# A change to a kernel

A Trainium2 kernel in raw Bass. Each change is traced through the code before it is run; then its result is given, and at the end why.

## The inputs

From the reference program:

~~~python
kernel_name = 'mk_conv_preact_d2_conv_nchw512_r2_ba38c7'
~~~

The reference program's inputs, by name, type and shape:

~~~text
x: float32 [4, 256, 32, 32]
L0_conv_ln_w: float32 [256]
L0_conv_ln_b: float32 [256]
L0_conv_q_w: float32 [256, 256]
L0_conv_k_w: float32 [256, 256]
L0_conv_v_w: float32 [256, 256]
L0_conv_o_w: float32 [256, 256]
L0_conv_W1: float32 [8, 32, 32]
L0_conv_b1: float32 [8, 1, 32]
L0_conv_ttt_ln_w: float32 [8, 32]
L0_conv_ttt_ln_b: float32 [8, 32]
L0_conv_lr_w: float32 [8, 1, 256]
L0_conv_lr_b: float32 [8, 1, 1]
L0_conv_tok_idx_delta: float32 [16]
L0_conv_post_w: float32 [256]
L0_conv_post_b: float32 [256]
L1_conv_W: float32 [256, 281]
L1_conv_bias: float32 [256]
~~~

## The kernel

This version passes the check below. Parts that the changes do not touch are left out, as marked.

~~~python
from contextlib import ExitStack
import numpy as np
import concourse.bass as bass
from concourse import mybir
F32 = mybir.dt.float32
ALU = mybir.AluOpType
ACT = mybir.ActivationFunctionType
AX = mybir.AxisListType
ds = bass.ds
P = 128
B, C, H, W_ = 4, 256, 32, 32
N = H * W_
NT = B * N
J = C // P
NH, HD, CS = 8, 32, 16
NC = N // CS
E = 2
BLK = 512
NBLK = NT // BLK
PER = N // BLK
GROUP = 8
KS = 5
S = KS * KS
PAD = KS // 2
RB = 4
NRB = H // RB
XW = W_ + 2 * PAD
# ... lines 28 to 30 left out
PARAM = dict(ln_w=J, ln_b=J, post_w=J, post_b=J, conv_b=J, g=E, bb=E, g_row=HD, b1_row=HD,
             delta=CS, lr_b=1, w1=J * HD)
def columns(widths):
    at, out = 0, {}
# ... lines 35 to 38 left out
CONST_AT, NCONST = columns(CONST)
PARAM_AT, NPARAM = columns(PARAM)
def build(nc, x, out, wq, wk, wv, wo, wlr, wx, ws, params, consts, rope):
    ctx = ExitStack()
    with ctx:
        def sb(name, shape):
            return ctx.enter_context(nc.sbuf_tensor(name, shape, F32))
        def sem(name):
            return ctx.enter_context(nc.semaphore(name))
        X = sb("X", [P, J, NT])
        KP = sb("KP", [P, J, NT])
        QP = sb("QP", [P, J, NT])
        TK = sb("TK", [P, J, 2, NT])
        TT, KN = TK[:, :, 0, :], TK[:, :, 1, :]
# ... lines 53 to 56 left out
        work = sb("work", [P, 7712])
        def pcol(name, i=0, n=1, rows=P):
            at = PARAM_AT[name][0] + i
            return par[0:rows, at:at + n]
# ... lines 61 to 65 left out
        gn_a, gn_c = scol(B * J), scol(B * J)
# ... lines 67 to 101 left out
        PS = ctx.enter_context(nc.psum_tensor("PS", [P, 8, BLK], F32))
# ... lines 103 to 106 left out
        def ccol(name, i=0, n=None, rows=P):
            at, w = CONST_AT[name]
# ... lines 109 to 169 left out
        carve = Carve()
# ... lines 171 to 248 left out
        def layer_norm(tag, src, sq, sd, eps, w, b, scale, spread_bank, ready=None, sums=None, at=None):
# ... lines 250 to 262 left out
                nc.gpsimd.tensor_tensor(sums[0], tile(i, 0), tile(i, 1), ALU.add).then_inc(q["add"], 1)
# ... lines 264 to 316 left out
            def pe_widen(pe, i, first):
# ... lines 318 to 322 left out
                for g in range(4):
# ... lines 324 to 326 left out
                    else:
                        rows = slice(HD * g, HD * g + HD)
# ... lines 329 to 331 left out
            def dve_scale(dve, i):
                dve.wait_ge(q["wide"], i + 1)
                for j in range(J):
# ... lines 335 to 337 left out
                    else:
                        quarters = tile(i, j).rearrange("p (g n) -> p g n", g=4)
                        nc.vector.tensor_tensor(quarters, quarters, PS[:, spread_bank:spread_bank + 4, 0:P],
                                                ALU.mult).then_inc(q["xh"], 1)
            def act_affine(act, i):
                for j in range(J):
                    act.wait_ge(s_k0, 2)
                    act.wait_ge(q["xh"], i * J + j + 1)
                    nc.scalar.activation(tile(i, j), tile(i, j), ACT.Identity, scale=pcol(w, j),
                                         bias=pcol(b, j)).then_inc(q["xn"], 1)
# ... lines 348 to 357 left out
        s_sp, s_qperm = sem("gn_spread"), sem("qperm")
        with nc.Block() as block:
            q1, xt, act_a, pe_mean, dve_center, act_square, pe_var, act_sd, dve_invert, pe_widen, dve_scale, \
                act_affine, pool_sum, pool_sum_squares = \
                layer_norm("ln1", X, sq, sd, eps5, "ln_w", "ln_b",
                           lambda act, i, j: nc.scalar.activation(
                               X[:, j, ds(i * BLK, BLK)], X[:, j, ds(i * BLK, BLK)], ACT.Identity,
                               scale=ga8[:, 0, j, ds(i, 1)], bias=ga8[:, 1, j, ds(i, 1)]),
                           1, sums=(sum_x, sum_sq))
            s_proj, s_kc, s_ksw, s_ksin, s_rope, s_tt, s_lr, s_kperm, s_ttf, s_tr, s_sig, s_spread, s_lrh = (
                sem(n) for n in ("proj", "kc", "ksw", "ksin", "rope", "tt", "lr", "kperm", "ttf", "lr_tr", "sig",
# ... lines 369 to 375 left out
            def _(sp):
                def permute(i, first):
                    if not first:
                        sp.wait_ge(s_kperm, i * 128)
                    sp.wait_ge(s_rope, i * 2 * J + J)
                    for k in range(J):
                        for a2 in range(2):
                            for e in range(E):
                                a = 2 * k + a2
                                r = 2 * HD * a2 + HD * e
                                sp.dma_start(KN[HD * a:HD * a + HD, e, ds(i * BLK, BLK)],
                                             KP[r:r + HD, k, ds(i * BLK, BLK)]).then_inc(s_kperm, 16)
# ... lines 388 to 390 left out
                sp.wait_ge(s_kperm, NBLK * 128)
                sp.wait_ge(s_sp2, 16)
            @block.tensor
            def _(pe):
                pe.wait_ge(s_w, 64)
                def proj(i, m, first):
# ... lines 397 to 407 left out
                    for j in range(J):
                        mm = nc.tensor.matmul(PS[:, 2 + m, :], lhs(j), xt(i, j), start=(j == 0), stop=(j == J - 1))
                    mm.then_inc(s_proj, 1)
                def rates(i):
                    pe.wait_ge(s_ksw, value(pe, i * (2 * J) + 1))
                    for j in range(J):
                        for g in range(4):
                            mm = nc.tensor.matmul(PS[HD * g:HD * g + HD, 2, 0:P], wl[:, j, :],
                                                  xt(i, j)[:, g * P:(g + 1) * P], start=(j == 0),
                                                  stop=(j == J - 1), skip_group_check=True)
                    mm.then_inc(s_proj, 1)
                def body(i, first):
                    if has(i, 2):
                        pe_mean(pe, i + 2, False)
                    if has(i, 1):
                        pe_var(pe, i + 1, False)
                    pe.wait_ge(q1["xn"], i * J + J)
                    for m in range(2 * J):
                        if m == J and has(i, 1):
                            pe_widen(pe, i + 1, False)
                        proj(i, m, first)
                    rates(i)
                    for m in range(2 * J, 3 * J):
                        proj(i, m, first)
# ... lines 432 to 446 left out
                for n in range(8):
                    for e in range(E):
                        for a in range(4):
                            mm = nc.tensor.matmul(
# ... lines 451 to 454 left out
                mm.then_inc(s_spread, 1)
            @block.vector
            def _(dve):
                def rope_in(i, m, first):
# ... lines 459 to 463 left out
                    nc.vector.tensor_tensor(kc[:, t, :], PS[:, 2 + m, :], cosT[:, h], ALU.mult).then_inc(s_kc, 1)
                    nc.vector.stream_shuffle(ksw[:, t, :], PS[:, 2 + m, :], swap).then_inc(s_ksw, 1)
                def finish_target(i):
                    dve.wait_ge(s_kperm, i * 128 + 128)
                    for j in range(J):
                        dve.wait_ge(s_tt, i * J + j + 1)
                        nc.vector.scalar_tensor_tensor(TT[:, j, ds(i * BLK, BLK)], KN[:, j, ds(i * BLK, BLK)],
                                                       pcol("g", j), TT[:, j, ds(i * BLK, BLK)],
                                                       ALU.mult, ALU.add).then_inc(s_ttf, 1)
                def body(i, first):
                    if has(i, 2):
                        dve_center(dve, i + 2)
                    if has(i, 1):
                        dve_invert(dve, i + 1)
                    for m in range(2 * J):
                        rope_in(i, m, first)
                        if m == J - 1 and has(i, 1):
                            dve_scale(dve, i + 1)
                    if not first:
                        finish_target(i - 1)
# ... lines 484 to 504 left out
            def _(pool):
                def rope_out(i, m):
# ... lines 507 to 509 left out
                    done = value(pool, i * (2 * J) + (m + 1))
                    pool.wait_ge(s_rt, 32)
                    pool.wait_ge(s_ksw, done)
                    nc.gpsimd.tensor_tensor(ksw[:, t, :], ksw[:, t, :], sinT[:, h], ALU.mult).then_inc(s_ksin, 1)
                    pool.wait_ge(s_rt, 32)
                    pool.wait_ge(s_ksin, done)
                    nc.gpsimd.tensor_tensor(dst, ksw[:, t, :], kc[:, t, :], ALU.add).then_inc(s_rope, 1)
                def body(i):
                    if has(i, 3):
                        pool_sum(pool, i + 3, False)
                    if has(i, 2):
                        pool_sum_squares(pool, i + 2, False)
                    for m in range(2 * J):
                        rope_out(i, m)
# ... lines 524 to 534 left out
            def _(act):
                def v_out(i, j):
                    act.wait_ge(s_proj, i * NPJ + 2 * J + j + 2)
                    nc.scalar.activation(TT[:, j, ds(i * BLK, BLK)], PS[:, 2 + 2 * J + j, :], ACT.Identity,
                                         scale=neg_g[:, j:j + 1], bias=bbg[:, j:j + 1]).then_inc(s_tt, 1)
# ... lines 540 to 543 left out
                def body(i):
                    if has(i, 1):
                        act_sd(act, i + 1, False)
                    if has(i, 3):
                        act_a(act, i + 3)
                    if has(i, 2):
                        act_square(act, i + 2, False)
                    if has(i, 1):
                        act_affine(act, i + 1)
                    lr_out(i)
                    for j in range(J):
                        v_out(i, j)
# ... lines 556 to 563 left out
                body(0)
                with act.Fori(1, NBLK - 3) as i:
                    body(i)
                for i in range(NBLK - 3, NBLK):
                    body(i)
# ... lines 569 to 574 left out
        carve = Carve()
        KT2 = [carve(J * B, E, CS) for _ in range(2)]
        QT2 = [carve(J * B, E, CS) for _ in range(2)]
        R = [carve(J, B, HD + 2 * CS) for _ in range(2)]
        TKH = [carve(2, B, HD) for _ in range(2)]
        KHX = [carve(B, E, HD) for _ in range(2)]
        S1 = [carve(B * 2, CS) for _ in range(2)]
        AM = [carve(B, 2, E, CS) for _ in range(2)]
        Bs = [carve(B, HD) for _ in range(2)]
        Z1, ZC, PZ, TS, SQ, YL, YC, WX = (carve(B, HD) for _ in range(8))
        YY = carve(2, B, HD)
        GL = [carve(B, HD) for _ in range(2)]
        ZQ = [carve(B, HD) for _ in range(2)]
        SQQ, ZN, ZT = (carve(B, HD) for _ in range(3))
        ss, sz, ssq, sd1 = (carve(B) for _ in range(4))
        vq = [carve(2 * B) for _ in range(2)]
        var1, sdq = [v[:, 0:B] for v in vq], [v[:, B:2 * B] for v in vq]
        lead = carve(2, B)
        sums, cc = carve(2 * B), carve(2, B)
        def bc(v, n=HD):
            return v.unsqueeze(2).broadcast_to([P, v.shape[1], n])
# ... lines 596 to 601 stand in the diff
        s_w2 = sem("w2")
        s_pre, s_wo, s_o, s_oc, s_x1, s_st2 = (sem(n) for n in ("pre", "wo", "o", "oc", "x1", "stats2"))
        ORDER = [i * PER + h for h in range(PER) for i in range(B)]
        s_xr = [sem(f"xr{b}") for b in range(B)]
        def gain(act, i, j):
            return nc.scalar.activation(blk_of(TT[:, j, :], ORDER[i]), blk_of(TT[:, j, :], ORDER[i]), ACT.Identity,
                                        scale=pcol("g", j), bias=pcol("bb", j))
        q2, ot, act_a, pe_mean, dve_center, act_square, pe_var, act_sd, dve_invert, pe_widen, \
            dve_scale, act_affine, _, _ = \
            layer_norm("ln2", TT, sq, sd, eps6, "post_w", "post_b", gain,
                       4, ready=s_pre, at=ORDER)
        with nc.Block() as block:
            names = ("init wcopy bcopy kt2 qt2 qr kr tkh khx base qbase corr s1 am z p sq ss sz zc v sd r ts y yp m u u2 "
                     "yl c w yc gl upd attn zq sqq ssq sdq rq zn zt ot").split()
            q = {n: sem(f"scan_{n}") for n in names}
            def chunk(t, c):
                return t.rearrange("p j (b n) -> p (j b) n", b=B)[:, :, ds(c * CS, CS)]
            def past(c, n):
                return c >= n if isinstance(c, int) else n <= 4
            def run_chunks(eng, body):
                for c in range(4):
                    body(c, c % 2)
                with eng.Fori(2, NC // 2 - 2) as pair:
                    c = pair * 2
                    body(c, 0)
                    body(c + 1, 1)
                for c in range(NC - 4, NC):
                    body(c, c % 2)
# ... lines 630 to 633 left out
            def _(pe):
# ... lines 635 to 641 left out
                def base(n, p, ready, state):
# ... lines 643 to 645 left out
                    pe.wait_ge(q["kr"], min(n + 1, NC - 1) if isinstance(n, int) else ready)
                    pe.wait_ge(q["wcopy"], state)
                    for b in range(B):
                        for k in range(J):
                            for a2 in range(2):
                                r, a = 2 * HD * a2, 2 * k + a2
                                mm = nc.tensor.matmul(
# ... lines 653 to 656 left out
                    mm.then_inc(q["base"], 1)
                def grads(width, bank, p, part):
                    for b in range(B):
                        for a in range(4):
                            mm = nc.tensor.matmul(PS[HD * a:HD * a + HD, bank, b * width:b * width + HD],
# ... lines 662 to 666 left out
                def update(p):
# ... lines 668 to 674 left out
                    for a in range(4):
                        rows = slice(HD * a, HD * a + HD)
                        mm = nc.tensor.matmul(PS[rows, BB, 0:B * HD], ones_blk[rows, rows],
                                              GL[p][rows, :, :].rearrange("p b d -> p (b d)"),
                                              start=False, stop=True, skip_group_check=True)
                    mm.then_inc(q["upd"], 1)
                def body(c, p):
                    o = 1 - p
                    done, now, nxt = value(pe, c), value(pe, c + 1), value(pe, c + 2)
                    before = value(pe, c - 1) if past(c, 2) else None
                    if past(c, 1):
                        pe.wait_ge(q["init"], 1)
                        pe.wait_ge(q["gl"], done)
                        pe.wait_ge(q["am"], done)
                        pe.wait_ge(q["s1"], now)
                        grads(ZW, ZB[p], o, 1).then_inc(q["corr"], 1)
                        pe.wait_ge(q["init"], 1)
                        pe.wait_ge(q["khx"], done)
                        pe.wait_ge(q["bcopy"], done)
                        update(o)
                        grads(HD, QB[o], o, 0).then_inc(q["attn"], 1)
                    else:
                        base(0, 0, 1, 1)
                    if not is_last(c):
                        base(c + 1, o, nxt, now)
                    pe.wait_ge(q["init"], 1)
                    pe.wait_ge(q["qt2"], now)
                    pe.wait_ge(q["wcopy"], now)
                    if past(c, 2):
                        pe.wait_ge(q["zq"], before)
                    for b in range(B):
                        for k in range(J):
                            for a2 in range(2):
                                r, a = 2 * HD * a2, 2 * k + a2
                                mm = nc.tensor.matmul(
                                    PS[HD * a:HD * a + HD, QB[p], b * HD:b * HD + HD],
                                    QT2[p][r:r + 64, k * B + b, :, :].rearrange("p e t -> p (e t)"),
                                    R[o][r:r + 64, k, b, 0:HD], start=(b == 0), stop=False,
                                    skip_group_check=True)
                    mm.then_inc(q["qbase"], 1)
# ... lines 715 to 719 left out
                def project(i, first):
# ... lines 721 to 725 left out
                    for m in range(J):
# ... lines 727 to 730 left out
                        for j in range(J):
                            mm = nc.tensor.matmul(PS[:, 2 + m, :], wsm[:, j, m * P:(m + 1) * P], ot(i, j),
                                                  start=(j == 0), stop=(j == J - 1))
                        mm.then_inc(s_o, 1)
# ... lines 735 to 742 left out
            def _(dve):
# ... lines 744 to 750 left out
                def out_rows(c, p):
# ... lines 752 to 754 left out
                    nc.vector.tensor_tensor(ZQ[p], PS[:, QB[p], 0:B * HD].rearrange("p (b d) -> p b d", b=B),
                                            Bs[p], ALU.add).then_inc(q["zq"], 1)
                def out_var(c):
                    dve.wait_ge(q["sqq"], c + 1)
                    nc.vector.tensor_reduce(ssq, SQQ, AX.X, ALU.add).then_inc(q["ssq"], 1)
# ... lines 760 to 767 left out
                def body(c, p):
# ... lines 769 to 779 left out
                    nc.vector.tensor_reduce(sz, Z1, AX.X, ALU.add).then_inc(q["sz"], 1)
                    dve.wait_ge(q["sq"], c + 1)
                    nc.vector.tensor_reduce(ss, SQ, AX.X, ALU.add).then_inc(q["ss"], 1)
# ... lines 783 to 791 left out
                    nc.vector.tensor_tensor(TS, TKH[p][:, 0, :, :], bc(sd1), ALU.mult).then_inc(q["ts"], 1)
# ... lines 793 to 800 left out
                    nc.vector.tensor_tensor(YY[:, 0, :, :], PZ, TS, ALU.add).then_inc(q["y"], 1)
                    dve.wait_ge(q["y"], c + 1)
                    dve.wait_ge(q["zc"], c + 1)
                    nc.vector.tensor_tensor(YY[:, 1, :, :], YY[:, 0, :, :], ZC, ALU.mult).then_inc(q["yp"], 1)
# ... lines 805 to 809 left out
                    nc.vector.scalar_tensor_tensor(
                        cc.rearrange("p s b -> p (s b)"), sums, -1.0 / HD,
                        lead.rearrange("p s b -> p (s b)"), ALU.mult, ALU.mult).then_inc(q["c"], 1)
                    dve.wait_ge(q["c"], c + 1)
                    nc.vector.tensor_tensor(WX, ZC, bc(cc[:, 1, :]), ALU.mult).then_inc(q["w"], 1)
                    dve.wait_ge(q["yl"], c + 1)
                    nc.vector.tensor_tensor(YC, YL, bc(cc[:, 0, :]), ALU.add).then_inc(q["yc"], 1)
                    dve.wait_ge(q["w"], c + 1)
                    dve.wait_ge(q["yc"], c + 1)
                    nc.vector.tensor_tensor(GL[p], WX, YC, ALU.add).then_inc(q["gl"], 1)
# ... lines 820 to 844 left out
                def statistics(i):
                    for m in range(J):
                        dve.wait_ge(s_x1, i * J + m + 1)
                        nc.vector.bn_stats(
                            stat.rearrange("p (k s) -> p k s", s=6)[:, ORDER[i] * J + m, :],
                            blk_of(KN[:, m, :], ORDER[i])).then_inc(s_st2, 1)
# ... lines 851 to 863 left out
            def _(pool):
                def blocks(c, p):
                    if past(c, 2):
                        pool.wait_ge(q["base"], c - 1)
                    nc.gpsimd.tensor_tensor(
                        KT2[p], chunk(KP, c).unsqueeze(2).broadcast_to([P, J * B, E, CS]),
                        ccol("emask_k").unsqueeze(1).unsqueeze(3).broadcast_to([P, J * B, E, CS]),
                        ALU.mult).then_inc(q["kt2"], 1)
                def queries(c, p):
                    if past(c, 2):
                        pool.wait_ge(q["base"], c - 1)
                    nc.gpsimd.tensor_copy(R[p].rearrange("p k b n -> p (k b) n")[:, :, HD:HD + CS],
                                          chunk(QP, c)).then_inc(q["qr"], 1)
                def masks(c, p):
# ... lines 878 to 880 left out
                    nc.gpsimd.tensor_tensor(
                        AM[p].rearrange("p b s e t -> p (b s) e t"),
                        S1[p].unsqueeze(2).broadcast_to([P, 2 * B, E, CS]),
                        mask2.rearrange("p (k e t) -> p k e t", e=E, t=CS), ALU.mult).then_inc(q["am"], 1)
                def out_norm(c, p):
                    if past(c, 1):
                        pool.wait_ge(q["zt"], c + 0)
                    nc.gpsimd.tensor_tensor(ZN, ZQ[p], bc(sdq[1 - p]), ALU.mult).then_inc(q["zn"], 1)
                def body(c, p):
                    if past(c, 1) and not is_last(c):
                        pool.wait_ge(q["p"], c + 1)
                        blocks(c + 1, 1 - p)
                    pool.wait_ge(q["r"], c + 1)
                    nc.gpsimd.tensor_tensor(lead[:, 0, :], var1[p], lrh[:, ds(c, 1), :].squeeze(1), ALU.mult
                                            ).then_inc(q["u"], 1)
                    pool.wait_ge(q["u"], c + 1)
                    nc.gpsimd.tensor_tensor(lead[:, 1, :], var1[p], lead[:, 0, :], ALU.mult).then_inc(q["u2"], 1)
                    pool.wait_ge(q["y"], c + 1)
                    nc.gpsimd.tensor_tensor(YL, YY[:, 0, :, :], bc(lead[:, 0, :]), ALU.mult).then_inc(q["yl"], 1)
                    if c == PRE_AT:
                        pre(0)
                    pool.wait_ge(q["gl"], c + 1)
                    if past(c, 3):
                        out_norm(c - 3, 1 - p)
                    if not is_last(c):
                        masks(c + 1, 1 - p)
                    if not near_end(c):
                        queries(c + 2, p)
# ... lines 909 to 912 left out
                def pre(i):
                    for j in range(J):
                        pool.wait_ge(q2["in"], i * J + j + 1)
                        pool.wait_ge(s_qperm, 16 * 2 * J * E)
                        nc.gpsimd.tensor_tensor(blk_of(TT[:, j, :], ORDER[i]), blk_of(TT[:, j, :], ORDER[i]),
                                                blk_of(X[:, j, :], ORDER[i]), ALU.add).then_inc(s_pre, 1)
                def residual(i):
                    pool.wait_ge(s_xr[ORDER[i] // PER], 16)
                    for m in range(J):
                        pool.wait_ge(s_oc, i * J + m + 1)
                        nc.gpsimd.tensor_tensor(blk_of(KN[:, m, :], ORDER[i]), blk_of(X[:, m, :], ORDER[i]),
                                                blk_of(KN[:, m, :], ORDER[i]), ALU.add).then_inc(s_x1, 1)
                for c in range(NC):
                    body(c, c % 2)
                for c in (NC - 3, NC - 2, NC - 1):
                    pool.wait_ge(q["rq"], c - NC + 4)
                    out_norm(c, c % 2)
                    if c == NC - 3:
# ... lines 931 to 939 stand in the diff
            def _(act):
                wb = PS[:, WB:WB + J, 0:B * HD].rearrange("p k (b d) -> p k b d", b=B)
                def state_w(p):
                    for k in range(J):
                        w = nc.scalar.activation(R[p][:, k, :, 0:HD], wb[:, k, :, :], ACT.Copy)
                    return w
                def state_b(p):
                    nc.scalar.activation(Bs[p], PS[:, BB, 0:B * HD].rearrange("p (b d) -> p b d", b=B),
                                         ACT.Copy).then_inc(q["bcopy"], 1)
                def khx(c, p):
                    act.wait_ge(q["tkh"], c + 1)
                    for e in range(E):
                        kx = nc.scalar.activation(KHX[p][:, :, e, :], TKH[p][:, 1, :, :], ACT.Copy,
                                                  scale=upd_mask[:, e:e + 1])
                    kx.then_inc(q["khx"], 1)
                def next_k(c, p):
                    if past(c, 2):
                        act.wait_ge(q["base"], c - 1)
                    nc.scalar.activation(R[p].rearrange("p k b n -> p (k b) n")[:, :, HD + CS:ZW],
                                         chunk(KP, c + 1), ACT.Copy).then_inc(q["kr"], 1)
                def qt2(c, p):
                    if past(c, 2):
                        act.wait_ge(q["qbase"], c - 1)
                    for e in range(E):
                        a = nc.scalar.activation(QT2[p][:, :, e, :], chunk(QP, c), ACT.Copy,
                                                 scale=ccol("emask_k", e, 1))
                    a.then_inc(q["qt2"], 1)
                def products(c, p):
                    act.wait_ge(q["base"], c + 1)
                    nc.scalar.activation(
                        S1[p].rearrange("p (b s) t -> p b (s t)", b=B),
                        PS[:, ZB[p], 0:B * ZW].rearrange("p (b n) -> p b n", b=B)[:, :, HD:ZW],
                        ACT.Identity, bias=one).then_inc(q["s1"], 1)
# ... lines 973 to 975 left out
                def out_sd(c, p):
# ... lines 977 to 979 left out
                    nc.scalar.activation(sdq[1 - p], ssq, ACT.Sqrt, bias=eps6, scale=1.0 / HD).then_inc(q["sdq"], 1)
                def out_store(c):
                    act.wait_ge(q["zt"], c + 1)
                    nc.scalar.activation(
                        TT.rearrange("p e (b n) -> p e b n", b=B)[:, :, :, ds(c * CS, CS)],
                        ZT.rearrange("p b (e t) -> p e b t", e=E), ACT.Copy).then_inc(q["ot"], 1)
                def body(c, p):
                    act.wait_ge(q["z"], c + 1)
                    nc.scalar.activation(SQ, Z1, ACT.Square).then_inc(q["sq"], 1)
                    act.wait_ge(q["ss"], c + 1)
                    nc.scalar.activation(sd1, ss, ACT.Sqrt, bias=eps6, scale=1.0 / HD).then_inc(q["sd"], 1)
                    if past(c, 1):
                        act.wait_ge(q["u2"], c + 0)
                    nc.scalar.activation(var1[p], ss, ACT.Identity, bias=eps6, scale=1.0 / HD).then_inc(q["v"], 1)
                    if past(c, 1):
                        act.wait_ge(q["upd"], c + 0)
                        state_w(1 - p).then_inc(q["wcopy"], 1)
                        state_b(p)
                    if GAIN_AT <= c < GAIN_AT + B * J:
                        i, j = divmod(c - GAIN_AT, J)
                        act.wait_ge(q["ot"], NC // PER)
                        gain(act, i, j).then_inc(q2["in"], 1)
                    khx(c, p)
                    if not is_last(c):
                        products(c + 1, 1 - p)
                        qt2(c + 1, 1 - p)
                    if not isinstance(c, int) or c + 3 < NC:
                        next_k(c + 2, p)
                    if past(c, 2):
                        out_sd(c - 2, p)
                    if past(c, 1):
                        out_square(c - 1, 1 - p)
                    if past(c, 4):
                        out_store(c - 4)
# ... lines 1014 to 1020 left out
                qt2(0, 0)
                for c in range(NC):
                    body(c, c % 2)
# ... lines 1024 to 1051 left out
                for i in range(NBLK):
                    follow(i)
                output(NBLK - 1)
            @block.sync
            def _(sp):
                for k in range(J):
                    for a2 in range(2):
                        for e in range(E):
                            a = 2 * k + a2
                            r = 2 * HD * a2 + HD * e
                            sp.dma_start(X[HD * a:HD * a + HD, e, :], QP[r:r + HD, k, :]).then_inc(s_qperm, 16)
                sp.dma_start(wsm[:, :, :], wo).then_inc(s_wo, 16)
                sp.wait_ge(s_qperm, 16 * 2 * J * E)
                sp.wait_ge(q["tkh"], NC)
                for b in range(B):
                    sp.dma_start(KN[:, :, b * N:(b + 1) * N], xv[:, :, b, :]).then_inc(s_xr[b], 16)
                sp.wait_ge(q["qbase"], NC)
# ... lines 1069 to 1083 stand in the diff
        carve = Carve()
        DST, SRC = [], [G.rearrange("p (r w) -> p r w", w=XW)]
        at = [flat(QP), NG]
        for k, (r, w, _, kept) in enumerate(STAGES):
            n = r * kept
            if at[1] + n > J * NT:
                at = [TT[:, 0, :], 0]
            DST.append(at[0][:, at[1]:at[1] + n].rearrange("p (r w) -> p r w", w=kept))
            if k + 1 < len(STAGES):
                SRC.append(at[0][:, at[1]:at[1] + n].rearrange("p (r w) -> p r w", w=STAGES[k + 1][1]))
            at[1] += n
        TMP = [flat(X)[:, k * 2048:k * 2048 + r * kept].rearrange("p (r w) -> p r w", w=kept)
# ... lines 1096 to 1159 stand in the diff
                            for j in range(J):
                                for r in range(RB):
                                    row = RB * rb + r
                                    mm = nc.tensor.matmul(
                                        PS[W_ * r:W_ * r + W_, g % 2, (rb % 2) * GW:(rb % 2 + 1) * GW],
                                        XP[b % 3][:, j, PAD + row, :],
                                        XP[b % 3][:, j, row:row + KS, :].rearrange("p r x -> p (r x)"),
                                        start=(j == 0), stop=(j == J - 1), skip_group_check=True)
# ... lines 1168 to 1177 stand in the diff
                    pe.wait_ge(s_dn, b + 1)
                    if b:
                        pe.wait_ge(s_dtc, b * 2)
                    for h in range(PER):
                        nc.tensor.transpose(PS[:, 4 + h, 0:P], DN[:, 4 * h:4 * h + 4, :].rearrange(
                            "p g s -> p (g s)"), ident).then_inc(s_dt, 1)
                def described(b):
                    for step in range(CV):
# ... lines 1186 to 1197 stand in the diff
                for b in range(B):
                    if b + 1 < B:
                        gram(b + 1)
                    conv(b, 0)
                    conv(b, 1)
                    turn(b)
                    conv(b, 2)
                    conv(b, 3)
                    described(b)
            @block.vector
            def _(dve):
                def body(b, first):
                    for k, (r, w, sh, kept) in enumerate(STAGES):
                        if k == 0:
                            dve.wait_ge(s_gs, b * (NRB // 2) + NRB // 2)
                        else:
                            dve.wait_ge(s_st, b * NS + k)
                        nc.vector.tensor_scalar(TMP[k], SRC[k][:, :, sh:sh + kept], ccol("shift_on", FIRST_BIT + k, 1), None,
                                                ALU.mult).then_inc(s_tmp, 1)
                        dve.wait_ge(s_tmp, b * NS + k + 1)
                        nc.vector.scalar_tensor_tensor(DST[k], SRC[k][:, :, 0:kept], ccol("shift_off", FIRST_BIT + k, 1),
                                                       TMP[k], ALU.mult, ALU.add).then_inc(s_st, 1)
                    dve.wait_ge(s_st, b * NS + NS)
                    D = DST[-1].rearrange("p (a r) w -> p a (r w)", r=KS)
                    nc.vector.tensor_tensor(DSQ, D, D, ALU.mult).then_inc(s_dsq, 1)
                    dve.wait_ge(s_dsq, b + 1)
                    nc.vector.tensor_reduce(nrm, DSQ, AX.X, ALU.add).then_inc(s_dss, 1)
                    dve.wait_ge(s_dsd, b + 1)
# ... lines 1226 to 1256 stand in the diff
                    for g in range(NRB // 2):
                        act.wait_ge(s_gram, b * (NRB // 2) + g + 1)
                        nc.scalar.activation(
                            G.rearrange("p (a r x) -> p a r x", a=NRB, x=XW)[:, 2 * g:2 * g + 2, :, PAD:PAD + W_]
                            .rearrange("p a r x -> p (a r) x"),
                            PS[:, g % 2, 0:2 * GW].rearrange("p (r x) -> p r x", x=W_), ACT.Copy
                        ).then_inc(s_gs, 1)
                def norm(b):
                    act.wait_ge(s_dss, b + 1)
                    nc.scalar.activation(nrm, nrm, ACT.Sqrt, bias=eps6).then_inc(s_dsd, 1)
                def descriptor(b):
                    if b:
                        act.wait_ge(s_conv, b * CV)
                    for h in range(2):
# ... lines 1271 to 1293 stand in the diff
def constants():
    p = np.arange(P)
    row_e, row_t = (p // CS) % E, p % CS
    c = {}
    c["ident"] = np.eye(P)
    c["mean_c"] = np.full((P, P), 1.0 / C)
    c["mean_g"] = (p[:, None] // GROUP == p[None, :] // GROUP) / GROUP
    c["chunk_ones"] = p[:, None] // CS == p[None, :] // CS
    c["emask"] = row_e[:, None] == np.arange(E)
    c["emask_k"] = ((p // HD) % E)[:, None] == np.arange(E)
    col_e, col_t = np.divmod(np.arange(E * CS), CS)
    c["causal"] = (row_e[:, None] == col_e) & (row_t[:, None] <= col_t)
    c["inv_t"] = np.broadcast_to((1.0 / np.arange(1, CS + 1, dtype=np.float32)), (P, CS))
    r, xx = np.divmod(p, W_)
    bits = np.stack([(r >> 1) & 1, r & 1] + [(xx >> k) & 1 for k in (4, 3, 2, 1, 0)], 1)
    c["shift_on"], c["shift_off"] = bits, 1 - bits
    c["spread"] = np.concatenate([(p[:, None] == n * CS + col_t[None, :]) * (col_e == e) / HD
# ... lines 1311 to 1313 left out
    angle = np.arange(N, dtype=np.float32)[None, :] * inv[:, None]
# ... lines 1315 to 1318 left out
def kernel(x, L0_conv_ln_w, L0_conv_ln_b, L0_conv_q_w, L0_conv_k_w, L0_conv_v_w, L0_conv_o_w, L0_conv_W1,
# ... lines 1320 to 1325 left out
    rows = [4 * e + g for g in range(4) for e in range(E)]
# ... lines 1327 to 1332 left out
    pars = dict(
        ln_w=channels(L0_conv_ln_w), ln_b=channels(L0_conv_ln_b), post_w=channels(L0_conv_post_w),
        post_b=channels(L0_conv_post_b), conv_b=channels(L1_conv_bias),
        g=channels(a(L0_conv_ttt_ln_w).reshape(C)), bb=channels(a(L0_conv_ttt_ln_b).reshape(C)),
        g_row=np.repeat(a(L0_conv_ttt_ln_w)[rows], CS, 0),
        b1_row=np.repeat(a(L0_conv_b1).reshape(NH, HD)[rows], CS, 0),
# ... lines 1339 to 1343 left out
    arrays = dict(
# ... lines 1345 to 1349 left out
        params=np.ascontiguousarray(np.concatenate([pars[k] for k in PARAM], 1)),
# ... lines 1351 to 1359 left out
~~~

## The check

Each version is built for the chip and then run in the instruction-level simulator with its race detector on. The run must end, and the outputs must be finite and agree with the reference within bounds. A version can fail by a data race, a semaphore race, a deadlock, NaN or inf, wrong values, a read of memory that it has not written, or a refusal by the build. The simulator fills memory that was never written with NaN and refuses most reads of bytes that still belong to an earlier tile. The race detector takes semaphore waits and drains, with what follows from them, as order. Queue order serves between TensorE's matmuls and transposes, except in the row-tile case below; on another engine it does not order a compute instruction's write after an earlier compute instruction's read, whatever the distance. It also counts as data races, when nothing orders them, two engines on one PSUM bank and 32-partition quadrant, reads included; two matmuls from different row tiles of one tiling mode into one bank and quadrant; and two Pool instructions in which different Q7 cores both read or both write the same 16 partitions, the cores being counted from each operand's start partition. A wait on an engine's compute instruction covers its earlier compute instructions. Most reads of SBUF or PSUM bytes last written under another tensor's name are refused, padding included.

## Change 1, to the kernel above

~~~diff
--- before.py
+++ after.py
@@ -596,6 +596,15 @@
         WB, BB, ZB, QB = 0, 2, (3, 4), (5, 6)
         ZW = HD + 2 * CS
         sq, sd = carve(J, BLK), carve(P)
+        flat = lambda t: t[:, :, :].rearrange("p j n -> p (j n)")
+        NXP = J * XW * W_
+        XP = [flat(KP)[:, s * NXP:(s + 1) * NXP].rearrange("p (j r x) -> p j r x", j=J, x=W_)
+              for s in range(3)]
+        NG = NRB * KS * XW
+        GW = KS * W_
+        G = flat(QP)[:, 0:NG]
+        DN = work[:, 0:NRB * HD].rearrange("p (a s) -> p a s", a=NRB)
+        s_pad = sem("pad")
         spare = KP[:, :, :].rearrange("p j n -> p (j n)")[:, 3 * J * (H + 2 * PAD) * W_:]
         wxt = spare[:, 0:J * C].rearrange("p (j c) -> p j c", j=J)
         wsw = spare[:, J * C:J * C + C]
@@ -931,9 +940,23 @@
                         pre(1)
                 pre(2)
                 pre(3)
+                def pads():
+                    pool.wait_ge(q["kr"], NC)
+                    pool.wait_ge(q["qt2"], NC)
+                    pool.wait_ge(q["qbase"], NC)
+                    for t in XP:
+                        nc.gpsimd.memset(t[:, :, 0:PAD, :], 0.0)
+                        nc.gpsimd.memset(t[:, :, XW - PAD:XW, :], 0.0)
+                    nc.gpsimd.memset(DN, 0.0).then_inc(s_pad, 1)
+                    pool.wait_ge(s_pad, 1)
+                    nc.gpsimd.memset(DN[:, :, S:S + 1], 1.0)
+                    g3 = G.rearrange("p (r x) -> p r x", x=XW)
+                    nc.gpsimd.memset(g3[:, :, 0:PAD], 0.0)
+                    nc.gpsimd.memset(g3[:, :, XW - PAD:XW], 0.0).then_inc(s_pad, 1)
                 for i in range(NBLK - 4):
                     pre(i + 4)
                     residual(i)
+                pads()
                 for i in range(NBLK - 4, NBLK):
                     residual(i)
             @block.scalar
@@ -1069,15 +1092,13 @@
                 sp.dma_start(wxt, wx).then_inc(s_w2, 16)
                 for g in range(4):
                     sp.dma_start(wsw[HD * g:HD * g + S, :], ws).then_inc(s_w2, 16)
+                    for o in range(J):
+                        at = PARAM_AT["conv_b"][0] + o
+                        sp.dma_start(wsw[HD * g + S:HD * g + S + 1, o * P:(o + 1) * P],
+                                     params[:, at:at + 1].rearrange("p o -> o p"),
+                                     allow_slow_non_contiguous=True).then_inc(s_w2, 16)
         with nc.Block() as block:
             group_norm(block, KN, "gn2", have_stats=True)
-        flat = lambda t: t[:, :, :].rearrange("p j n -> p (j n)")
-        NXP = J * XW * W_
-        XP = [flat(KP)[:, s * NXP:(s + 1) * NXP].rearrange("p (j r x) -> p j r x", j=J, x=W_)
-              for s in range(3)]
-        NG = NRB * KS * XW
-        GW = KS * W_
-        G = flat(QP)[:, 0:NG]
         STAGES = [(NRB * KS, XW, 16, 20), (NRB * KS, 20, 8, 12), (NRB * KS, 12, 4, 8),
                   (NRB * KS, 8, 2, 6), (NRB * KS, 6, 1, KS)]
         FIRST_BIT = 2
@@ -1096,64 +1117,67 @@
                for k, (r, w, _, kept) in zip((0, 1, 2, 0, 1), STAGES)]
         YB = [TT[:, 1, s * 2048:(s + 1) * 2048].rearrange("p (k n) -> p k n", k=PER * J)
               for s in range(2)]
-        DN = carve(NRB, HD)
+        carve(NRB, HD)
         DSQ = carve(NRB, S)
         nrm = carve(NRB)
         DT = carve(PER, P)
         ov = out.rearrange("b (j p) n -> p j b n", p=P)
         with nc.Block() as block:
-            (s_pad, s_xg, s_gram, s_gs, s_tmp, s_st, s_dsq, s_dss, s_dsd, s_dr, s_dn, s_dt, s_dtc,
+            (s_xg, s_gram, s_gs, s_tmp, s_st, s_dsq, s_dss, s_dsd, s_dr, s_dn, s_dt, s_dtc,
              s_conv, s_relu, s_y) = (
-                sem(n) for n in ("pad", "xg", "gram", "gs", "btmp", "bstage", "dsq", "dss", "dsd", "dr",
+                sem(n) for n in ("xg", "gram", "gs", "btmp", "bstage", "dsq", "dss", "dsd", "dr",
                                  "dn", "dt", "dtc", "conv", "relu", "yfin"))
             s_out = [sem(f"out{s}") for s in range(2)]
-            s_ylast, s_part, s_zero = sem("ylast"), sem("described_part"), sem("dn_zero")
+            s_part = sem("described_part")
             NS = len(STAGES)
-            s_x0 = sem("x0_dve")
+            s_x0, s_xa, s_yd = sem("x0_dve"), sem("x0_act"), sem("yfin_dve")
             CV = PER * J
             CB = (2, 3, 6, 7)
+            NY = CV - J
+            def bank(b, k):
+                return CB[k] if b < B - 1 else k
             @block.sync
             def _(sp):
-                def store(b, p, h):
-                    if b == B - 1 and h == PER - 1:
-                        sp.wait_ge(s_ylast, 1)
-                        sp.wait_ge(s_y, b * CV + (h + 1) * J - 1)
+                def store(b, k):
+                    h, o = divmod(k, J)
+                    sp.dma_start(ov[:, o, ds(b, 1), h * BLK:(h + 1) * BLK].rearrange("p b n -> p (b n)"),
+                                 YB[b % 2][:, k, :]).then_inc(s_out[b % 2], 16)
+                for b in range(B - 1):
+                    sp.wait_ge(s_y, (b + 1) * J)
+                    store(b, 0)
+                    store(b, 1)
+                    sp.wait_ge(s_yd, (b + 1) * NY)
+                    store(b, 2)
+                    store(b, 3)
+                for k, done in ((1, 1), (2, 2), (0, 0), (3, 3)):
+                    if done:
+                        sp.wait_ge(s_yd, (B - 1) * NY + done)
                     else:
-                        sp.wait_ge(s_y, b * CV + (h + 1) * J)
-                    for o in range(J):
-                        sp.dma_start(ov[:, o, ds(b, 1), h * BLK:(h + 1) * BLK].rearrange("p b n -> p (b n)"),
-                                     YB[p][:, h * J + o, :]).then_inc(s_out[p], 16)
-                for b in range(B):
-                    for h in range(PER):
-                        store(b, b % 2, h)
+                        sp.wait_ge(s_y, (B - 1) * J + 1)
+                    store(B - 1, k)
                 for p in range(2):
                     sp.wait_ge(s_out[p], 16 * CV * B // 2)
             @block.gpsimd
             def _(pool):
-                for p in range(3):
-                    nc.gpsimd.memset(XP[p][:, :, 0:PAD, :], 0.0)
-                    nc.gpsimd.memset(XP[p][:, :, XW - PAD:XW, :], 0.0)
-                g3 = G.rearrange("p (r x) -> p r x", x=XW)
-                nc.gpsimd.memset(DN, 0.0).then_inc(s_zero, 1)
-                nc.gpsimd.memset(g3[:, :, 0:PAD], 0.0)
-                nc.gpsimd.memset(g3[:, :, XW - PAD:XW], 0.0).then_inc(s_pad, 1)
-                def fin(b, p, k):
+                def fin(b, k):
                     h, o = divmod(k, J)
-                    pool.wait_ge(s_relu, b * CV + k + 1)
-                    nc.gpsimd.tensor_tensor(YB[p][:, k, :], YB[p][:, k, :],
-                                            KN[:, o, ds(b * N + h * BLK, BLK)], ALU.add).then_inc(s_y, 1)
+                    pool.wait_ge(s_relu, b * J + k + 1)
+                    nc.gpsimd.tensor_tensor(YB[b % 2][:, k, :], YB[b % 2][:, k, :],
+                                            KN[:, o, b * N + h * BLK:b * N + (h + 1) * BLK], ALU.add).then_inc(s_y, 1)
                 for b in range(B):
-                    for k in range(CV - (b == B - 1)):
-                        fin(b, b % 2, k)
+                    for k in range(J if b < B - 1 else 1):
+                        fin(b, k)
             @block.tensor
             def _(pe):
-                pe.wait_ge(s_w2, 80)
-                pe.wait_ge(s_pad, 1)
+                pe.wait_ge(s_w2, 16 * 13)
+                pe.wait_ge(s_pad, 2)
                 def gram(b):
-                    if b == 0:
-                        pe.wait_ge(s_x0, 1)
-                    pe.wait_ge(s_xg, b * J + 1 if b == 0 else b * J + J - 1)
+                    if b:
+                        pe.wait_ge(s_xg, b * J)
                     for g in range(NRB // 2):
+                        if b == 0 and g < PER:
+                            pe.wait_ge(s_x0, g + 1)
+                            pe.wait_ge(s_xa, g + 1)
                         if b or g >= 2:
                             pe.wait_ge(s_gs, b * (NRB // 2) + g - 1)
                         for rb in (2 * g, 2 * g + 1):
@@ -1168,10 +1192,16 @@
                         mm.then_inc(s_gram, 1)
                 def conv(b, k):
                     h, o = divmod(k, J)
-                    if b:
-                        pe.wait_ge(s_relu, (b - 1) * CV + k + 1)
+                    if b == B - 1 and k < J:
+                        pe.wait_ge(s_gs, b * (NRB // 2) + NRB // 2 - 1 + k)
+                    elif b == B - 1:
+                        pe.wait_ge(s_relu, (b - 1) * J + k - 1)
+                    elif b and k < J:
+                        pe.wait_ge(s_relu, (b - 1) * J + k + 1)
+                    elif b:
+                        pe.wait_ge(s_yd, (b - 1) * NY + k - J + 1)
                     for j in range(J):
-                        nc.tensor.matmul(PS[:, CB[k], :], wxt[:, j, o * P:(o + 1) * P],
+                        nc.tensor.matmul(PS[:, bank(b, k), :], wxt[:, j, o * P:(o + 1) * P],
                                          XP[b % 3][:, j, PAD + 16 * h:PAD + 16 * h + 16, :].rearrange(
                                              "p r x -> p (r x)"), start=(j == 0), stop=(j == J - 1))
                 def turn(b):
@@ -1186,12 +1216,12 @@
                         for k in range(CV):
                             h, o = divmod(k, J)
                             g = (k + step) % CV
-                            rows = slice(HD * g, HD * g + S)
+                            rows = slice(HD * g, HD * g + S + 1)
                             if step:
                                 pe.wait_ge(s_part, b * CV * (CV - 1) + (step - 1) * CV + k + 1)
                             else:
                                 pe.wait_ge(s_dtc, b * PER + h + 1)
-                            mm = nc.tensor.matmul(PS[:, CB[k], g * P:(g + 1) * P], wsw[rows, o * P:(o + 1) * P],
+                            mm = nc.tensor.matmul(PS[:, bank(b, k), g * P:(g + 1) * P], wsw[rows, o * P:(o + 1) * P],
                                                   DT[rows, h, :], start=False, stop=True, skip_group_check=True)
                             mm.then_inc(s_part if step < CV - 1 else s_conv, 1)
                 gram(0)
@@ -1226,31 +1256,47 @@
                     nc.vector.reciprocal(nrm, nrm).then_inc(s_dr, 1)
                     dve.wait_ge(s_dr, b + 1)
                     if first:
-                        dve.wait_ge(s_zero, 1)
+                        dve.wait_ge(s_pad, 2)
                     else:
                         dve.wait_ge(s_dt, b * 2)
                     nc.vector.tensor_tensor(DN[:, :, 0:S], D, nrm.unsqueeze(2).broadcast_to([P, NRB, S]), ALU.mult
                                             ).then_inc(s_dn, 1)
                 j = J - 1
-                nc.vector.tensor_scalar(XP[0][:, j, PAD:PAD + H, :].rearrange("p r x -> p (r x)"), KN[:, j, 0:N],
-                                        gn_a[:, j:j + 1], gn_c[:, j:j + 1], ALU.mult, ALU.add).then_inc(s_x0, 1)
+                for h in range(PER):
+                    nc.vector.tensor_scalar(
+                        XP[0][:, j, PAD + h * H // 2:PAD + (h + 1) * H // 2, :].rearrange("p r x -> p (r x)"),
+                        KN[:, j, h * BLK:(h + 1) * BLK], gn_a[:, j:j + 1], gn_c[:, j:j + 1], ALU.mult, ALU.add
+                    ).then_inc(s_x0, 1)
+                def finish(b):
+                    if b >= 2:
+                        dve.wait_ge(s_out[b % 2], (b // 2) * 16 * CV)
+                    for k in range(J if b < B - 1 else 1, CV):
+                        h, o = divmod(k, J)
+                        dve.wait_ge(s_conv, b * CV + k + 1)
+                        nc.vector.scalar_tensor_tensor(
+                            YB[b % 2][:, k, :], PS[:, bank(b, k), :], 0.0,
+                            KN[:, o, b * N + h * BLK:b * N + (h + 1) * BLK], ALU.max, ALU.add).then_inc(s_yd, 1)
                 body(0, True)
-                with dve.Fori(1, B) as b:
-                    body(b, False)
-                k = CV - 1
-                dve.wait_ge(s_relu, B * CV)
-                nc.vector.tensor_tensor(YB[1][:, k, :], YB[1][:, k, :], KN[:, J - 1, NT - BLK:NT], ALU.add
-                                        ).then_inc(s_ylast, 1)
+                for b in range(B):
+                    if b + 1 < B:
+                        body(b + 1, False)
+                    finish(b)
             @block.scalar
             def _(act):
-                def scale(b, n=J):
+                def scale(b):
                     if b >= 3:
                         act.wait_ge(s_conv, (b - 2) * CV)
-                    for j in range(n):
+                    for j in range(J):
                         nc.scalar.activation(
                             XP[b % 3][:, j, PAD:PAD + H, :].rearrange("p r x -> p (r x)"),
                             KN[:, j, b * N:(b + 1) * N], ACT.Identity, scale=gn_a[:, b * J + j:b * J + j + 1],
                             bias=gn_c[:, b * J + j:b * J + j + 1]).then_inc(s_xg, 1)
+                def scale_first():
+                    for h in range(PER):
+                        nc.scalar.activation(
+                            XP[0][:, 0, PAD + h * H // 2:PAD + (h + 1) * H // 2, :].rearrange("p r x -> p (r x)"),
+                            KN[:, 0, h * BLK:(h + 1) * BLK], ACT.Identity, scale=gn_a[:, 0:1], bias=gn_c[:, 0:1]
+                        ).then_inc(s_xa, 1)
                 def evacuate(b):
                     if b:
                         act.wait_ge(s_st, (b - 1) * NS + 1)
@@ -1271,23 +1317,19 @@
                         act.wait_ge(s_dt, b * 2 + h + 1)
                         nc.scalar.activation(DT[:, h, :], PS[:, 4 + h, 0:P], ACT.Copy).then_inc(s_dtc, 1)
                 def relu(b):
-                    p = b % 2
                     if b >= 2:
-                        act.wait_ge(s_out[p], (b // 2) * 16 * CV)
-                    for k in range(CV):
-                        h, o = divmod(k, J)
+                        act.wait_ge(s_out[b % 2], (b // 2) * 16 * CV)
+                    for k in range(J if b < B - 1 else 1):
                         act.wait_ge(s_conv, b * CV + k + 1)
-                        nc.scalar.activation(YB[p][:, k, :], PS[:, CB[k], :], ACT.Relu,
-                                             bias=pcol("conv_b", o)).then_inc(s_relu, 1)
-                scale(0, 1)
+                        nc.scalar.activation(YB[b % 2][:, k, :], PS[:, bank(b, k), :], ACT.Relu).then_inc(s_relu, 1)
+                scale_first()
                 scale(1)
                 evacuate(0)
-                scale(2)
                 for b in range(B):
                     if b + 1 < B:
                         evacuate(b + 1)
                     norm(b)
-                    if 3 <= b + 2 < B:
+                    if b + 2 < B:
                         scale(b + 2)
                     descriptor(b)
                     relu(b)
~~~

### Trace

1. Hunks in order.
   - 596: moves `flat`, `XP` (KP), `G` (QP) up; makes `DN` `work[:, 0:NRB * HD]`; makes semaphore `pad`.
   - 931: adds `pads()` on Pool inside the scan block, called before the last four `residual(i)`; waits on `kr`, `qt2`, `qbase`.
   - 1069: eight DMAs put the conv bias in row S of each `wsw` quarter; `s_w2`.
   - 1069 to 1096: drops the old definitions; `carve(NRB, HD)` becomes a placeholder.
   - 1096: new semaphores `s_xa`, `s_yd`; `bank(b, k)`; new store order; Pool `fin` shrinks; PE waits `s_w2` 208 and `s_pad` 2; `gram(0)` waits halves.
   - 1168 to 1186: `conv` waits and banks; `described` uses S+1 rows.
   - 1226: DVE splits the first scale and gains `finish`.
   - 1271: ACT `relu` loses its bias and does fewer blocks; `scale_first`.

2. `DN` memory. NRB = 32/4 = 8, so `DN` is 8*32 = 256 columns. In the scan carve the first piece is `KT2[0]`, J*B*E*CS = 2*4*2*16 = 256 columns, if `Carve` starts at column 0 (its body is left out). Does `pads` overwrite a block still read? `KT2[0]` is written by Pool itself and read by PE in `base`. PE body 63 issues `qbase` after all `base` calls, and a wait on that engine's instruction covers earlier ones; `pool.wait_ge(q["qbase"], NC)` closes the read side. The placeholder keeps `DSQ` and `nrm` off it.

3. Can each of the three waits in `pads` be met? NC = 1024/16 = 64.
   - `qbase`: one increment per PE body, c = 0..63, total 64. Met.
   - `qt2`: `qt2(0, 0)` is one, then `qt2(c + 1, 1 - p)` under `not is_last(c)` for c = 0..62, 63 more. Total 64. Met.
   - `kr`: the printed increment is in `next_k`. The body calls `next_k(c + 2, p)` under `c + 3 < NC`, that is c = 0..60, arguments 2..62: 61 increments. Arguments 0 and 1 must come from the prologue, whose lines 1014 to 1020 are left out. That gives 63.

4. Is there a 64th `kr`? `next_k(c)` copies `chunk(KP, c + 1)`, columns (c+1)*16 to (c+1)*16+16 of 1024. Argument 63 would ask for chunk 64, columns 1024 to 1040, which do not exist. So distinct arguments run 0..62, which is 63. The consumer agrees: `base` waits `min(n + 1, NC - 1)` on `kr`. For n = 0 it waits 1, for n = 62 it waits 63, and for n = 63 the plain n+1 would be 64 but the cap lowers it to 63. A cap at NC-1 is needed only if 64 is never reached. An additional increment ahead of `next_k(0)` would also make the wait of 1 for n = 0 too weak. The left-out prologue could in principle hold a spare increment, but the cap speaks against one. The count stays at 63 against a wait for 64.

5. What does the stalled wait hold up? Pool runs `pre` and `residual` for i = 0..3, with `pre(4)` to `pre(7)` mixed in, then stops at `pool.wait_ge(q["kr"], NC)`. `residual(4..7)` never issue, so `s_x1` stops at 4*J = 8. DVE `statistics(4)` waits `s_x1 >= 9` and stalls. The scan block cannot end, and the later blocks never begin. Nothing later in ACT increments `kr`, since `next_k` is only a scan step. The run hangs.

6. Remaining places, as if `pads` were passed. Pads of `XP` end at 3*2*36*32 = 6912 columns of KP; `spare` begins there, so `wxt` and `wsw` are untouched. KP's ACT readers are covered by the `kr` wait at any value of 63, its Pool readers by Pool's own waits and PE order. `G` covers QP columns 0 to 8*5*36 = 1440; `qt2` readers are covered by 64, and the QP-to-X DMAs by the `s_qperm` wait in `pre`. `pool.wait_ge(s_pad, 1)` orders the ones column after the zeroing memset.

7. `s_w2`: one `wxt`, four `ws`, eight bias DMAs, 13*16 = 208 = `16 * 13`. Rows HD*g+25 hold the bias, and `slice(HD * g, HD * g + S + 1)` now includes them. `DT` row 25 of each quarter is the transpose of the ones column, so the bias is added by matmul with K = 26.

8. Last batch b = 3, banks 0..3. `conv(3, 0)` waits `s_gs` 12+4-1 = 15 and `conv(3, 1)` waits 16: the last uses of gram banks 0 and 1 by ACT. `conv(3, 2)` waits `s_relu` 4+1 = 5 and `conv(3, 3)` waits 6: ACT's reads of banks 2 and 3 for b = 2. All reachable, since relu gives 2+2+2. A middle trip, `conv(1, 2)`, waits `s_yd` 1, given by `finish(0)` after `described(0)`; PE issued that earlier. `body(1)` precedes `finish(0)` on DVE and needs only `gram(1)` and `turn(0)`, both issued before `described(0)`. No cycle.

9. Stores: `s_yd` totals 2+2+2+3 = 9, and the last wait is 6+3 = 9. `s_y` totals 2+2+2+1 = 7, and the wait is 3*2+1 = 7. `s_out` gets 4 stores times 2 batches times 16 = 128 per parity, which equals `16 * CV * B // 2`. `gram(0)` needs `s_x0` and `s_xa` 1 then 2, and each has two increments. `finish` gives DVE one PSUM input and KN from SBUF, which is legal.

10. Weighing. The conv block balances in the counts followed. The deciding line is `pool.wait_ge(q["kr"], NC)`: 63 increments against 64, supported by the `c + 3 < NC` guard, by the absence of a chunk 64 and by the `NC - 1` cap in `base`. It holds on every schedule and comes before anything in the conv block. The forecast is a hang in the scan block, with the unseen prologue as the only doubt.

Verdict before the run: it deadlocks (chance of passing: 7 in 100).

### Result

The version deadlocked.

~~~text
DeadlockException: Deadlock detected!
simulate(): machine quiescent with 18 timeline(s) still parked — deadlock:
  core 0 I-2613: parked on SemWait { wait: SyncWait { sync_type: semaphore, id: 169, ant_name: Some("ln2_xh"), wait_mode: sem_ge_imm, wait_value: Some(14), wait_reg: None }, receive_overhead_ns: 12 }
  core 0 I-5472: parked on SemWait { wait: SyncWait { sync_type: semaphore, id: 155, ant_name: Some("x1"), wait_mode: sem_ge_imm, wait_value: Some(9), wait_reg: None }, receive_overhead_ns: 7 }
  core 0 I-6649: parked on SemWait { wait: SyncWait { sync_type: semaphore, id: 179, ant_name: Some("scan_kr"), wait_mode: sem_ge_imm, wait_value: Some(64), wait_reg: None }, receive_overhead_ns: 8 }
[cut]
~~~

## Trying a fix

Steps 3 to 5 found this fault. `scan_kr` parked at 64 is the first wait of `pads`; `next_k` has only 63 chunks to copy, so `NC - 1` is the full count. `x1` parked at 9 is `statistics(4)`, starved because `residual(4)` never issues.

~~~diff
--- before.py
+++ after.py
@@ -942,5 +942,5 @@
                 pre(3)
                 def pads():
-                    pool.wait_ge(q["kr"], NC)
+                    pool.wait_ge(q["kr"], NC - 1)
                     pool.wait_ge(q["qt2"], NC)
                     pool.wait_ge(q["qbase"], NC)
~~~

The count 63 is one that `base` already waits for, so Pool passes and still starts its memsets after ACT's last read of KP. The waits for 64 on `qt2` and `qbase` match their printed increments. The remaining risk lies in code not reached so far: left-out readers of `work[:, 0:256]`, the transposed bias DMAs, and the new bank and store order. Their counts balance in the printed lines, so a pass is likely. Chance of passing: 85 in 100.

The patched version passed the check.

The run confirms that 63 `kr` increments arrive, two of which the cause took from the left-out prologue without saying so. It also shows no second fault in the scan or conv block on this run; the patched version was not run on a chip. The patch cures the fault and gives up nothing: `pads()` stays in the scan block and waits for every `next_k` copy. The other hunks passed together, so none is proven alone. The try is wrong to count the transposed bias DMAs as code not reached: they stand behind `sp.wait_ge(q["qbase"], NC)`, and nothing in that path of SP waits for `pads()`.

## Why change 1 failed

A `wait_ge` for more than all the increments that a semaphore receives never passes. This rule comes from the code; no checker rule is involved, so a chip would hang as well (not run).

Before the change the pad memsets stood in the conv block. The end of the scan block kept them behind the readers of KP, and no Pool line had to state a final count of `kr`.

The trace in hindsight. Steps 3 to 5 decided it, and they hold.

Step 8 is false in "needs only `gram(1)` and `turn(0)`". `body(1)` also has `dve.wait_ge(s_dsd, b + 1)`, so it needs `s_dsd` 2 from ACT's `norm(1)`. That stands after `relu(0)` and `evacuate(2)`, hence after `described(0)` and `gram(2)`. PE reaches these without `finish(0)`, so no cycle follows there.

Steps 3 and 4 rested on the left-out prologue for two increments; the run of the patched version settles that doubt. Step 2 rested on the left-out `Carve`; the patched version keeps that placement and passed.

To carry over. When a new wait uses a loop constant as the final count of an existing semaphore, add up every increment of that semaphore: a prefetching producer that skips the first chunk gives one fewer than the chunk count, and a cap such as `min(n + 1, NC - 1)` at another waiter is a hint at the true total.
